# A change to a kernel

A Trainium2 kernel in Tile. Each change is traced through the code before it is run; then its result is given, and at the end why.

## The kernel

This version passes the check below. Lines that stand in the diff are not repeated here, as marked.

~~~python
from contextlib import ExitStack
import concourse.bass as bass
import concourse.tile as tile
from concourse import mybir
# ... lines 5 to 10 stand in the diff
PSUM = bass.MemoryType.PSUM
DRAM = bass.MemoryType.DRAM
P = 128
E = 256
KC = E // P
HD = 16
W = 64
TB = 512
NT = TB // P
NEG = -1.0e30
LOW = -3.0e38
EPS = 1e-5
@with_exitstack
def adaln_block_kernel(
    ctx: ExitStack,
    tc: tile.TileContext,
    x: bass.AP,
    w_qkv_t: bass.AP,
    w_out_t: bass.AP,
# ... lines 30 to 38 stand in the diff
):
    nc = tc.nc
# ... lines 41 to 51 stand in the diff
    xs = []
    for b in range(NB):
        xs.append(keep.tile([P, NT, E], F32, tag=f"x{b}", name=f"x{b}"))
    x_v = x.rearrange("(b t p) d -> b p t d", p=P, t=NT)
    out_v = out.rearrange("(b t p) d -> b p t d", p=P, t=NT)
    c_sb = const.tile([P, KC], F32, name="c_sb")
    wqkv = const.tile([P, KC, 3 * E], F32, name="wqkv")
    wo = const.tile([P, KC, E], F32, name="wo")
# ... lines 60 to 68 stand in the diff
    make_identity(nc, ident)
    eps_b = const.tile([P, 1], F32, name="eps_b")
    nc.vector.memset(eps_b, EPS)
    parity = const.tile([P, 2], F32, name="parity")
    by_parity = ident[:, :].rearrange("p (a t d) -> p t a d", t=2, d=HD)
    for par in range(2):
        nc.vector.tensor_reduce(parity[:, par : par + 1], by_parity[:, par], AX.XY, ALU.add)
    nc.vector.tensor_scalar(parity, parity, HD**-0.5, None, ALU.mult)
    mask = const.tile([P, 4, 2 * W], F32, name="mask")
    mask0 = const.tile([P, 4, 2 * W], F32, name="mask0")
    nc.gpsimd.memset(mask[0:W], 0.0)
    nc.gpsimd.affine_select(
        out=mask[0:W], in_=mask[0:W], compare_op=ALU.is_ge, fill=NEG, base=0,
        pattern=[[0, 4], [1, 2 * W]], channel_multiplier=-1,
    )
    nc.gpsimd.affine_select(
        out=mask[0:W], in_=mask[0:W], compare_op=ALU.is_ge, fill=NEG, base=W,
        pattern=[[0, 4], [-1, 2 * W]], channel_multiplier=1,
    )
# ... lines 88 to 103 stand in the diff
            st = pool.tile([P, 6], F32, tag="st", name="st")
            nc.vector.bn_stats(st, xb[:, t, :])
            nc.vector.bn_aggr(mv[:, t, :], st)
        yield
        nc.scalar.activation(rstd, mv[:, :, 1], AF.Sqrt, bias=eps_b[:, 0:1])
        nc.vector.reciprocal(rstd, rstd)
        xn = pool.tile([P, NT, E], F32, tag="xn", name="xn")
        for t in range(NT):
            nc.vector.tensor_scalar(
# ... lines 113 to 118 stand in the diff
            for t in range(NT):
                nc.tensor.transpose(ps[:, t, :], xn[:, t, k * P : (k + 1) * P], ident)
            nc.scalar.activation(
# ... lines 122 to 144 stand in the diff
        wmod = wm.tile([P, KC, 6 * E], F32, name="wmod")
        nc.sync.dma_start(out=c_sb, in_=c)
        nc.sync.dma_start(out=xs[0], in_=x_v[0])
        nc.sync.dma_start(out=wmod, in_=rows(w_mod))
        nc.sync.dma_start(out=wqkv, in_=rows(w_qkv_t))
        for b in range(1, NB):
            nc.sync.dma_start(out=xs[b], in_=x_v[b])
        nc.sync.dma_start(out=wo, in_=rows(w_out_t))
# ... lines 153 to 166 stand in the diff
        for v in range(6):
            for m in range(KC):
                for k in range(KC):
                    nc.tensor.matmul(
                        ps[:, v, m : m + 1],
                        lhsT=wmod[:, k, v * E + m * P : v * E + (m + 1) * P],
                        rhs=sc[:, k : k + 1],
                        start=(k == 0),
                        stop=(k == KC - 1),
                    )
        nc.vector.tensor_copy(mod, ps)
# ... lines 178 to 198 stand in the diff
        nc.vector.memset(ve_next[0:W], 0.0)
        def front(b):
            nonlocal k_before, ve_next
            yield from norm_t(wa, ps_mm, xs[b], 0, hT[b])
            qz = wa.tile([P, KC, TB // W, 2, W], F32, tag="qz", name="qz")
            kT = wa.tile([P, KC, W + TB], F32, tag="kT", name="kT")
            for m in range(KC):
                yield
                ps = ps_mm.tile([P, TB], F32, tag="mm", name="ps_q")
                for k in range(KC):
                    nc.tensor.matmul(
                        ps, lhsT=wqkv[:, k, m * P : (m + 1) * P], rhs=hT[b][:, k, :],
                        start=(k == 0), stop=(k == KC - 1),
                    )
                by_chunk = ps[:, :].rearrange("p (n q) -> p n q", q=W)
                nc.vector.tensor_scalar(qz[:, m, :, 0, :], by_chunk, parity[:, 0:1], None, ALU.mult)
                nc.scalar.mul(qz[:, m, :, 1, :], by_chunk, parity[:, 1:2])
            for m in range(KC):
                yield
                ps = ps_mm.tile([P, TB], F32, tag="mm", name="ps_k")
                for k in range(KC):
                    nc.tensor.matmul(
                        ps, lhsT=wqkv[:, k, E + m * P : E + (m + 1) * P], rhs=hT[b][:, k, :],
                        start=(k == 0), stop=(k == KC - 1),
                    )
                nc.scalar.copy(kT[:, m, W:], ps)
            if k_before is None:
                nc.vector.memset(kT[:, :, 0:W], 0.0)
            else:
                nc.vector.tensor_copy(kT[:, :, 0:W], k_before[:, :, TB:])
            k_before = kT
            window = []
            for t in range(NT):
                yield
                vo = wv.tile([P, E], F32, tag="vo", name="vo")
                ve, ve_next = ve_next, wv.tile([P, E], F32, tag="ve", name="ve")
                ps = ps_mm.tile([P, E], F32, tag="mm", name="ps_v")
                for k in range(KC):
                    nc.tensor.matmul(
                        ps, lhsT=hT[b][:, k, t * P : (t + 1) * P], rhs=wqkv[:, k, 2 * E :],
                        start=(k == 0), stop=(k == KC - 1),
                    )
                nc.scalar.copy(vo, ps)
                nc.vector.tensor_copy(ve[W:P], ps[0:W])
                nc.vector.tensor_copy(ve_next[0:W], ps[W:P])
                window += [ve, vo]
            heads[b] = qz, kT, window
        def attention(b, beside):
            qz, kT, window = heads.pop(b)
            oT = wa.tile([P, KC, TB], F32, tag="oT", name="oT")
            def softmax(half, m, r, state):
                s = ps_s.tile([P, 4, 2 * W], F32, tag="s", name="s")
                at = slice(32 * r, 32 * r + 32)
                for n in range(4):
                    ch = 4 * half + n
                    nc.tensor.matmul(
                        s[:, n, :],
                        lhsT=qz[at, m, ch].rearrange("p h q -> p (h q)"),
                        rhs=kT[at, m, ch * W : (ch + 2) * W],
                        start=True,
                        stop=True,
                    )
                sm = wa.tile([P, 4, 2 * W], F32, tag="sm", name="sm", bufs=3)
                nc.vector.tensor_tensor(sm, s, mask0 if b == 0 and half == 0 else mask, ALU.add)
                top = wa.tile([P, 4], F32, tag="top", name="top", bufs=4)
                nc.vector.tensor_reduce(top, sm, AX.X, ALU.max, negate=True)
                for n in range(4):
                    nc.scalar.activation(
                        sm[:, n, :], sm[:, n, :], AF.Exp, bias=top[:, n : n + 1],
                        accum_out=state["sum"][:, r, n : n + 1],
                    )
                return sm
            def values(half, m, r, p, state):
                pt = ps_t.tile([P, 4, P], F32, tag="pt", name="pt")
                for n in range(4):
                    nc.tensor.transpose(pt[:, n, :], p[:, n, :], ident)
                pT = wa.tile([P, 4, P], F32, tag="pT", name="pT")
                nc.vector.tensor_copy(pT, pt)
                if r == 0:
                    state["av"] = ps_av.tile([P, 4, 4, 2 * HD], F32, tag="av", name="av")
                g = m * P + 32 * r
                for n in range(4):
                    nc.tensor.matmul(
                        state["av"][:, r, n, :], lhsT=pT[:, n, :],
                        rhs=window[4 * half + n][:, g : g + 32],
                        start=True, stop=True,
                    )
                if r < 3:
                    return
                inv = wa.tile([P, 4, 4], F32, tag="inv", name="inv")
                nc.vector.reciprocal(inv, state["sum"])
                if m == 0:
                    state["o"][0] = wa.tile([P, 2, E], F32, tag="o", name="o")
                o = state["o"][0]
                for par in range(2):
                    src = slice(W * par, W * par + W)
                    av_v = state["av"][src].rearrange("p r (t u) d -> p u t r d", u=2)
                    inv_v = inv[src].rearrange("p r (t u) -> p u t r", u=2)
                    for u in range(2):
                        dst = o[W * u : W * u + W, :, m * P : (m + 1) * P]
                        dst = dst.rearrange("p t (r h d) -> p h t r d", h=2, d=HD)
                        nc.vector.tensor_tensor(
                            dst[:, par],
                            av_v[:, u, :, :, par * HD : (par + 1) * HD],
                            inv_v[:, u].unsqueeze(3).to_broadcast([W, 2, 4, HD]),
                            ALU.mult,
                        )
                if m == KC - 1:
                    ps = ps_mm.tile([P, KC, 2, P], F32, tag="mm", name="ps_o")
                    for k in range(KC):
                        for t in range(2):
                            nc.tensor.transpose(ps[:, k, t, :], o[:, t, k * P : (k + 1) * P], ident)
                    nc.scalar.copy(
                        oT[:, :, half * 2 * P : (half + 1) * 2 * P],
                        ps[:, :, :, :].rearrange("p k t q -> p k (t q)"),
                    )
            waiting = None
            for half in range(2):
                o_of = [None]
                for m in range(KC):
                    state = {"o": o_of}
                    state["sum"] = wa.tile([P, 4, 4], F32, tag="sum", name="sum")
                    for r in range(4):
                        p = softmax(half, m, r, state)
                        if waiting is not None:
                            values(*waiting)
                        waiting = (half, m, r, p, state)
                        for g in beside:
                            next(g, None)
            values(*waiting)
            for g in beside:
                for _ in g:
# ... lines 331 to 348 stand in the diff
                for k in range(KC):
                    nc.tensor.matmul(
                        ps[:, t].rearrange("p g e -> p (g e)"),
                        lhsT=hT[b][:, k, t * P : (t + 1) * P], rhs=wr[:, k, :],
                        start=(k == 0), stop=(k == KC - 1),
                    )
            gu = wa.tile([P, NT, 2, NE], F32, tag="gu", name="gu")
            nc.vector.tensor_copy(gu, ps)
            shape = [P, NT, NE]
            sr = sigmoid(wa, shape, gu[:, :, 0, :], "sr")
            nc.vector.tensor_tensor(sr, sr, gu[:, :, 0, :], ALU.mult)
            nc.vector.tensor_tensor(sr, sr, gu[:, :, 1, :], ALU.mult)
            nc.scalar.activation(sr, sr, AF.Abs)
            yield
            stat = wa.tile([P, 2, NT], F32, tag="stat", name="stat")
            nc.vector.tensor_reduce(stat[:, 0, :], sr, AX.X, ALU.max)
            nc.vector.tensor_tensor(
                sr, sr, stat[:, 0, :].unsqueeze(2).to_broadcast(shape), ALU.subtract
            )
            nc.scalar.activation(sr, sr, AF.Exp)
            yield
            nc.vector.tensor_reduce(stat[:, 1, :], sr, AX.X, ALU.add)
            nc.vector.reciprocal(stat[:, 1, :], stat[:, 1, :])
            nc.vector.tensor_tensor(
                sr, sr, stat[:, 1, :].unsqueeze(2).to_broadcast(shape), ALU.mult
            )
            biased = wa.tile([P, NT, NE + 8], F32, tag="biased", name="biased")
            nc.vector.memset(biased[:, :, NE:], LOW)
            nc.vector.tensor_tensor(
                biased[:, :, 0:NE], sr, bias_b[:, :].unsqueeze(1).to_broadcast(shape), ALU.add
            )
            top8 = wa.tile([P, NT, 8], F32, tag="top8", name="top8")
            found = wa.tile([P, NT, NE + 8], F32, tag="found", name="found")
            for t in range(NT):
                nc.vector.max(out=top8[:, t, :], in_=biased[:, t, 0:NE])
            nc.vector.memset(top8[:, :, TOPK:], LOW)
            for t in range(NT):
                nc.vector.match_replace(
                    out=found[:, t, :], in_to_replace=top8[:, t, :], in_values=biased[:, t, :],
# ... lines 388 to 412 stand in the diff
        ended = None
        for b in range(NB):
            beside = ([] if ended is None else [ended]) + ([front(b + 1)] if b + 1 < NB else [])
# ... lines 416 to 476 stand in the diff
        "w_out_t": a["L0_attn_w_out"].T,
# ... lines 478 to 488 stand in the diff
    nc = bacc.Bacc("TRN2", target_bir_lowering=False, num_devices=1)
    arrays, args = {}, {}
    for name, v in laid.items():
        v = np.ascontiguousarray(v)
        arrays[f"in_{name}"] = v
        args[name] = nc.dram_tensor(
            f"in_{name}", v.shape, mybir.dt.from_np(v.dtype), kind="ExternalInput"
        ).ap()
    shape = laid["x"].shape
    args["out"] = nc.dram_tensor("out_x", shape, F32, kind="ExternalOutput").ap()
    with tile.TileContext(nc) as tc:
        adaln_block_kernel(tc, **args)
    r = run_bass_kernel_spmd(nc, [arrays], core_ids=[0])
    return r.results[0]["out_x"].reshape(a["L0_attn_x"].shape)
~~~

## The check

Each version is built for the chip and then run in the instruction-level simulator with its race detector on. The run must end, and the outputs must be finite and agree with the reference within bounds. A version can fail by a data race, a semaphore race, a deadlock, NaN or inf, wrong values, a read of memory that it has not written, or a refusal by the build. The simulator fills memory that was never written with NaN and refuses most reads of bytes that still belong to an earlier tile. Tile gives a tile its slot at its first write; tiles of one tag take their slots in the order in which the code first writes them, while other ready work may be reordered; a deadlock over slots is found when the kernel is built.

## Change 1, to the kernel above

~~~diff
--- before.py
+++ after.py
@@ -5,6 +5,8 @@
 from concourse.masks import make_identity
 from concourse._compat import with_exitstack
 F32 = mybir.dt.float32
+BF16 = mybir.dt.bfloat16
+I32 = mybir.dt.int32
 AF = mybir.ActivationFunctionType
 ALU = mybir.AluOpType
 AX = mybir.AxisListType
@@ -30,9 +32,11 @@
     w_router_t: bass.AP,
     extra_scale: bass.AP,
     extra_bias: bass.AP,
-    w_gate_t: bass.AP,
-    w_up_t: bass.AP,
+    w_gu_t: bass.AP,
     w_down_t: bass.AP,
+    s_gate_t: bass.AP,
+    s_up_t: bass.AP,
+    s_down_t: bass.AP,
     c: bass.AP,
     w_mod: bass.AP,
     out: bass.AP,
@@ -41,11 +45,17 @@
     S = x.shape[0]
     NB = S // TB
     NE = extra_scale.shape[1]
-    NF = w_gate_t.shape[1]
     TOPK = 4
-    DI = 176
-    NR = NE * DI
-    NJ = -(-NF // P)
+    DI = w_gu_t.shape[2] // 2
+    DH = DI // 2
+    SH = s_gate_t.shape[1]
+    SJ = -(-SH // P)
+    RS = S + P
+    NBLK = S * TOPK // P + NE - 1
+    RW = E + 4
+    FAR = 1 << 20
+    BIG = 65536.0
+    assert RS * (NE + 1) < BIG and NBLK <= P
     const = ctx.enter_context(tc.tile_pool(name="const", bufs=1))
     keep = ctx.enter_context(tc.tile_pool(name="keep", bufs=1))
     dram = ctx.enter_context(tc.tile_pool(name="dram", bufs=1, space=DRAM))
@@ -60,9 +70,10 @@
     wr = const.tile([P, KC, 2 * NE], F32, name="wr")
     scale_b = const.tile([P, NE], F32, name="scale_b")
     bias_b = const.tile([P, NE], F32, name="bias_b")
-    wg = const.tile([P, KC, NF], F32, name="wg")
-    wu = const.tile([P, KC, NF], F32, name="wu")
-    wd = const.tile([P, NJ, E], F32, name="wd")
+    wd = const.tile([DH, 2, NE, E], F32, name="wd")
+    sg = const.tile([P, KC, SH], F32, name="sg")
+    su = const.tile([P, KC, SH], F32, name="su")
+    sd = const.tile([P, SJ, E], F32, name="sd")
     def rows(w):
         return w.rearrange("(k p) n -> p k n", p=P)
     ident = const.tile([P, P], F32, name="ident")
@@ -88,16 +99,52 @@
     nc.vector.tensor_copy(mask[W:P], mask[0:W])
     nc.vector.tensor_copy(mask0, mask)
     nc.vector.memset(mask0[:, 0, 0:W], NEG)
+    before = const.tile([P, P], BF16, name="before")
+    nc.gpsimd.memset(before, 1.0)
+    nc.gpsimd.affine_select(
+        out=before, in_=before, compare_op=ALU.is_gt, fill=0.0, base=0,
+        pattern=[[1, P]], channel_multiplier=-1,
+    )
+    ones_b = const.tile([P, P], BF16, name="ones_b")
+    nc.vector.memset(ones_b, 1.0)
+    place = const.tile([P, S // P, TOPK], I32, name="place")
+    nc.gpsimd.iota(
+        place, pattern=[[P * TOPK, S // P], [1, TOPK]], base=0, channel_multiplier=TOPK
+    )
+    first_i = const.tile([P, NE], I32, name="first_i")
+    nc.gpsimd.iota(first_i, pattern=[[-RS, NE]], base=int(BIG), channel_multiplier=0)
+    first = const.tile([P, NE], F32, name="first")
+    nc.vector.tensor_copy(first, first_i)
+    step_i = const.tile([P, S // P], I32, name="step_i")
+    nc.gpsimd.iota(step_i, pattern=[[P, S // P]], base=0, channel_multiplier=0)
+    step = const.tile([P, S // P], F32, name="step")
+    nc.vector.tensor_copy(step, step_i)
+    lane_i = const.tile([P, 1], I32, name="lane_i")
+    nc.gpsimd.iota(lane_i, pattern=[[0, 1]], base=0, channel_multiplier=1)
+    lane = const.tile([P, 1], F32, name="lane")
+    nc.vector.tensor_copy(lane, lane_i)
+    ones_e = const.tile([P, NE], F32, name="ones_e")
+    nc.vector.memset(ones_e, 1.0)
+    blank = const.tile([P, RW], F32, name="blank")
+    nc.vector.memset(blank, 0.0)
+    nc.gpsimd.iota(
+        blank[:, E:].bitcast(I32), pattern=[[0, RW - E]], base=FAR, channel_multiplier=0
+    )
+    coef = const.tile([P, S // P, TOPK], F32, name="coef")
+    taken = const.tile([P, NE], BF16, name="taken")
+    nc.vector.memset(taken, 0.0)
     mod = const.tile([P, 6, KC], F32, name="mod")
     hT = [keep.tile([P, KC, TB], F32, tag=f"hT{b}", name=f"hT{b}") for b in range(NB)]
-    coef = [dram.tile([NE, TB], F32, tag=f"coef{b}", name=f"coef{b}") for b in range(NB)]
+    slots = dram.tile([RS * NE + P, RW], F32, name="slots")
+    results = dram.tile([S * TOPK, E], F32, name="results")
+    nc.sync.dma_start(out=slots[RS * NE :, :], in_=blank)
     def sigmoid(pool, shape, src, tag):
         t = pool.tile(shape, F32, tag=tag, name=tag)
         nc.scalar.activation(t, src, AF.Exp, scale=-1.0)
         nc.vector.tensor_scalar(t, t, 1.0, None, ALU.add)
         nc.vector.reciprocal(t, t)
         return t
-    def norm_t(pool, psum, xb, half, dst):
+    def norm_t(pool, psum, xb, half, dst, normed=None):
         mv = pool.tile([P, NT, 2], F32, tag="mv", name="mv")
         rstd = pool.tile([P, NT], F32, tag="rstd", name="rstd")
         for t in range(NT):
@@ -113,6 +160,8 @@
                 xn[:, t, :], xb[:, t, :], mv[:, t, 0:1], rstd[:, t : t + 1],
                 ALU.subtract, ALU.mult,
             )
+        if normed is not None:
+            normed.append(xn)
         for k in range(KC):
             yield
             ps = psum.tile([P, NT, P], F32, tag="mm", name="ps_xt")
@@ -122,23 +171,6 @@
                 dst[:, k, :], ps[:, :, :].rearrange("p t q -> p (t q)"), AF.Identity,
                 bias=mod[:, 3 * half, k : k + 1], scale=mod[:, 3 * half + 1, k : k + 1],
             )
-    def add_gated(pool, psum, ps_y, half, xb, dst):
-        ys = pool.tile([P, KC, TB], F32, tag="ys", name="ys", bufs=1)
-        for k in range(KC):
-            nc.vector.tensor_scalar(
-                ys[:, k, :], ps_y[k], mod[:, 3 * half + 2, k : k + 1], None, ALU.mult
-            )
-        for t2 in range(NT // 2):
-            ps = psum.tile([P, 2, E], F32, tag="mm", name="ps_y")
-            for t in range(2):
-                for k in range(KC):
-                    nc.tensor.transpose(
-                        ps[:, t, k * P : (k + 1) * P],
-                        ys[:, k, (2 * t2 + t) * P : (2 * t2 + t + 1) * P],
-                        ident,
-                    )
-            at = slice(2 * t2, 2 * t2 + 2)
-            nc.vector.tensor_tensor(dst[:, at, :], ps, xb[:, at, :], ALU.add)
     with tc.tile_pool(name="wm", bufs=1) as wm, tc.tile_pool(
         name="ps_w", bufs=1, space=PSUM
     ) as ps_w:
@@ -153,14 +185,15 @@
         nc.sync.dma_start(out=wr, in_=rows(w_router_t))
         nc.sync.dma_start(out=scale_b, in_=extra_scale.to_broadcast([P, NE]))
         nc.sync.dma_start(out=bias_b, in_=extra_bias.to_broadcast([P, NE]))
-        nc.sync.dma_start(out=wg, in_=rows(w_gate_t))
-        nc.sync.dma_start(out=wu, in_=rows(w_up_t))
-        full = NF // P
+        nc.sync.dma_start(out=sg, in_=rows(s_gate_t))
+        nc.sync.dma_start(out=su, in_=rows(s_up_t))
+        full = SH // P
         nc.sync.dma_start(
-            out=wd[:, 0:full, :], in_=w_down_t[0 : full * P].rearrange("(j p) n -> p j n", p=P)
+            out=sd[:, 0:full, :], in_=s_down_t[0 : full * P].rearrange("(j p) n -> p j n", p=P)
         )
-        if NF % P:
-            nc.sync.dma_start(out=wd[0 : NF % P, full, :], in_=w_down_t[full * P : NF])
+        if SH % P:
+            nc.sync.dma_start(out=sd[0 : SH % P, full, :], in_=s_down_t[full * P : SH])
+        nc.sync.dma_start(out=wd, in_=w_down_t)
         sc = sigmoid(wm, [P, KC], c_sb, "sc")
         nc.vector.tensor_tensor(sc, sc, c_sb, ALU.mult)
         ps = ps_w.tile([P, 6, KC], F32, tag="mm", name="ps_mod")
@@ -178,21 +211,42 @@
         for half in range(2):
             one = mod[:, 3 * half + 1, :]
             nc.vector.tensor_scalar(one, one, 1.0, None, ALU.add)
-            gate = mod[:, 3 * half + 2, :]
-            sign = wm.tile([P, KC], F32, tag=f"sign{half}", name="sign")
-            size = wm.tile([P, KC], F32, tag=f"size{half}", name="size")
-            nc.vector.tensor_scalar(sign, gate, 0.0, 2.0, ALU.is_ge, ALU.mult)
-            nc.vector.tensor_scalar(sign, sign, -1.0, None, ALU.add)
-            nc.vector.tensor_scalar(size, gate, -1.0, None, ALU.mult)
-            nc.vector.tensor_tensor(size, size, gate, ALU.max)
-            nc.vector.tensor_scalar(size, size, 0.25, None, ALU.max)
-            nc.vector.tensor_tensor(gate, sign, size, ALU.mult)
+        sc_rows = wm.tile([P, KC, P], F32, name="sc_rows")
+        nc.vector.tensor_copy(sc_rows, sc[:, :].unsqueeze(2).to_broadcast([P, KC, P]))
+        ps = ps_w.tile([P, 2, E], F32, tag="mm", name="ps_gate")
+        for half in range(2):
+            v = 3 * half + 2
+            for k in range(KC):
+                nc.tensor.matmul(
+                    ps[:, half, :], lhsT=sc_rows[:, k, :], rhs=wmod[:, k, v * E : (v + 1) * E],
+                    start=(k == 0), stop=(k == KC - 1),
+                )
+        gate = const.tile([P, 2, E], F32, name="gate")
+        nc.vector.tensor_copy(gate, ps)
+        sign = wm.tile([P, 2, E], F32, name="sign")
+        size = wm.tile([P, 2, E], F32, name="size")
+        nc.vector.tensor_scalar(sign, gate, 0.0, 2.0, ALU.is_ge, ALU.mult)
+        nc.vector.tensor_scalar(sign, sign, -1.0, None, ALU.add)
+        nc.vector.tensor_scalar(size, gate, -1.0, None, ALU.mult)
+        nc.vector.tensor_tensor(size, size, gate, ALU.max)
+        nc.vector.tensor_scalar(size, size, 0.25, None, ALU.max)
+        nc.vector.tensor_tensor(gate, sign, size, ALU.mult)
+        def scaled(engine, w, half):
+            g = gate[0 : w.shape[0], half, :].unsqueeze(1).to_broadcast(list(w.shape))
+            engine.tensor_tensor(w, w, g, ALU.mult)
+        scaled(nc.vector, wo[:, :, :], 0)
+        for j in range(SJ):
+            scaled(nc.gpsimd, sd[0 : min(P, SH - j * P), j : j + 1, :], 1)
+        for c2 in range(2):
+            for e in range(0, NE, 4):
+                scaled(nc.gpsimd, wd[:, c2, e : e + 4, :], 1)
     with ExitStack() as actx:
         wa = actx.enter_context(tc.tile_pool(name="wa", bufs=2))
         wv = actx.enter_context(tc.tile_pool(name="wv", bufs=10))
         ps_mm = actx.enter_context(tc.tile_pool(name="ps_mm", bufs=3, space=PSUM))
         ps_s = actx.enter_context(tc.tile_pool(name="ps_s", bufs=2, space=PSUM))
         ps_t = actx.enter_context(tc.tile_pool(name="ps_t", bufs=2, space=PSUM))
+        wr_ = actx.enter_context(tc.tile_pool(name="wr_", bufs=6))
         ps_av = actx.enter_context(tc.tile_pool(name="ps_av", bufs=1, space=PSUM))
         k_before = None
         ve_next = wv.tile([P, E], F32, tag="ve", name="ve")
@@ -331,18 +385,28 @@
                     pass
             return oT
         def back(b, oT):
-            ps_a = []
-            for m in range(KC):
-                ps = ps_mm.tile([P, TB], F32, tag="mm", name="ps_a")
-                for k in range(KC):
-                    nc.tensor.matmul(
-                        ps, lhsT=wo[:, k, m * P : (m + 1) * P], rhs=oT[:, k, :],
-                        start=(k == 0), stop=(k == KC - 1),
-                    )
-                ps_a.append(ps)
-            add_gated(wa, ps_mm, ps_a, 0, xs[b], xs[b])
+            for t2 in range(NT // 2):
+                ps = ps_mm.tile([P, 2, E], F32, tag="mm", name="ps_a")
+                for t in range(2):
+                    at = (2 * t2 + t) * P
+                    for k in range(KC):
+                        nc.tensor.matmul(
+                            ps[:, t, :], lhsT=oT[:, k, at : at + P], rhs=wo[:, k, :],
+                            start=(k == 0), stop=(k == KC - 1),
+                        )
+                at = slice(2 * t2, 2 * t2 + 2)
+                nc.vector.tensor_tensor(xs[b][:, at, :], ps, xs[b][:, at, :], ALU.add)
             yield
-            yield from norm_t(wa, ps_mm, xs[b], 1, hT[b])
+            normed = []
+            yield from norm_t(wa, ps_mm, xs[b], 1, hT[b], normed)
+            row = [wr_.tile([P, TOPK, RW], F32, tag="row", name="row") for _ in range(NT)]
+            for t in range(NT):
+                nc.gpsimd.tensor_copy(
+                    row[t][:, :, 0:E], normed[0][:, t : t + 1, :].to_broadcast([P, TOPK, E])
+                )
+                nc.gpsimd.tensor_copy(
+                    row[t][:, :, E : E + 1].bitcast(I32), place[:, b * NT + t, :].unsqueeze(2)
+                )
             yield
             ps = ps_mm.tile([P, NT, 2, NE], F32, tag="mm", name="ps_r")
             for t in range(NT):
@@ -388,25 +452,55 @@
                     imm_value=-LOW,
                 )
             yield
-            cf = wa.tile([P, NT, 32], F32, tag="cf", name="cf")
-            nc.vector.memset(cf, 0.0)
+            chosen = wa.tile([P, NT, NE], BF16, tag="chosen", name="chosen")
             nc.vector.tensor_tensor(
-                found[:, :, 0:NE], found[:, :, 0:NE], biased[:, :, 0:NE], ALU.not_equal
-            )
+                chosen, found[:, :, 0:NE], biased[:, :, 0:NE], ALU.not_equal
+            )
+            tiles = wa.tile([P, NT, NE], BF16, tag="tiles", name="tiles")
+            nc.vector.tensor_copy(tiles[:, 0, :], taken)
+            for t in range(1, NT):
+                nc.vector.tensor_tensor(
+                    tiles[:, t, :], tiles[:, t - 1, :], chosen[:, t - 1, :], ALU.add
+                )
+            nc.vector.tensor_tensor(taken, tiles[:, NT - 1, :], chosen[:, NT - 1, :], ALU.add)
             nc.vector.tensor_tensor(
                 sr, sr, scale_b[:, :].unsqueeze(1).to_broadcast(shape), ALU.mult
             )
             nc.vector.tensor_scalar(sr, sr, 1.0, None, ALU.add)
-            nc.vector.tensor_tensor(cf[:, :, 0:NE], sr, found[:, :, 0:NE], ALU.mult)
             yield
-            ps = ps_mm.tile([P, P], F32, tag="mm", name="ps_c")
-            nc.tensor.transpose(ps, cf[:, :, :].rearrange("p t e -> p (t e)"), ident)
-            cT = wa.tile([P, P], F32, tag="cT", name="cT")
-            nc.vector.tensor_copy(cT, ps)
-            for t in range(NT):
-                nc.sync.dma_start(
-                    out=coef[b][:, t * P : (t + 1) * P], in_=cT[32 * t : 32 * t + NE, :]
-                )
+            ps = ps_mm.tile([P, NT, NE], F32, tag="mm", name="ps_p")
+            nc.tensor.matmul(ps, lhsT=before, rhs=chosen, start=True, stop=False)
+            nc.tensor.matmul(ps, lhsT=ones_b, rhs=tiles, start=False, stop=True)
+            key = wa.tile([P, NT, NE], F32, tag="key", name="key")
+            nc.vector.tensor_tensor(
+                key, first[:, :].unsqueeze(1).to_broadcast(shape), ps, ALU.subtract
+            )
+            nc.vector.tensor_tensor(key, key, chosen, ALU.mult)
+            keys = wa.tile([P, NT, 8], F32, tag="keys", name="keys")
+            for t in range(NT):
+                nc.vector.max(out=keys[:, t, :], in_=key[:, t, :])
+            at = wr_.tile([P, NT, TOPK], I32, tag="at", name="at", bufs=2)
+            nc.vector.tensor_scalar(at, keys[:, :, 0:TOPK], -1.0, BIG, ALU.mult, ALU.add)
+            yield
+            for t in range(NT):
+                for i in range(TOPK):
+                    nc.gpsimd.indirect_dma_start(
+                        out=slots[:, :],
+                        out_offset=bass.IndirectOffsetOnAxis(ap=at[:, t, i : i + 1], axis=0),
+                        in_=row[t][:, i, :],
+                        in_offset=None,
+                        bounds_check=RS * NE - 1,
+                    )
+            same = wa.tile([P, NT, TOPK, NE], F32, tag="same", name="same")
+            wide = [P, NT, TOPK, NE]
+            nc.vector.tensor_tensor(
+                same, key[:, :, :].unsqueeze(2).to_broadcast(wide),
+                keys[:, :, 0:TOPK].unsqueeze(3).to_broadcast(wide), ALU.is_equal,
+            )
+            nc.vector.tensor_tensor(
+                same, same, sr[:, :, :].unsqueeze(2).to_broadcast(wide), ALU.mult
+            )
+            nc.vector.tensor_reduce(coef[:, b * NT : (b + 1) * NT, :], same, AX.X, ALU.add)
         heads = {}
         for _ in front(0):
             pass
@@ -416,61 +510,192 @@
             ended = back(b, attention(b, beside))
         for _ in ended:
             pass
+        ps = ps_mm.tile([P, NE], F32, tag="mm", name="ps_n")
+        nc.tensor.matmul(ps, lhsT=ones_b, rhs=taken, start=True, stop=True)
+        count = wa.tile([P, NE], F32, tag="count", name="count")
+        nc.vector.tensor_copy(count, ps)
+        fill_at = const.tile([P, NE], I32, name="fill_at")
+        nc.vector.tensor_copy(fill_at, count)
+        more = wa.tile([P, NE, S // P], F32, tag="more", name="more")
+        wide = [P, NE, S // P]
+        nc.vector.tensor_tensor(
+            more, count[:, :].unsqueeze(2).to_broadcast(wide),
+            step[:, :].unsqueeze(1).to_broadcast(wide), ALU.is_gt,
+        )
+        blocks = wa.tile([P, NE], F32, tag="blocks", name="blocks")
+        nc.vector.tensor_reduce(blocks, more, AX.X, ALU.add)
+        end = wa.tile([P, NE], F32, tag="end", name="end")
+        nc.vector.tensor_tensor_scan(end, ones_e, blocks, 0.0, ALU.mult, ALU.add)
+        past = wa.tile([P, NE], F32, tag="past", name="past")
+        nc.vector.tensor_scalar(past, end, lane[:, 0:1], None, ALU.is_le)
+        of = wa.tile([P, 2], F32, tag="of", name="of")
+        nc.vector.tensor_reduce(of[:, 0:1], past, AX.X, ALU.add)
+        nc.vector.tensor_tensor(past, past, end, ALU.mult)
+        nc.vector.tensor_reduce(of[:, 1:2], past, AX.X, ALU.max)
+        nc.vector.tensor_tensor(of[:, 1:2], lane, of[:, 1:2], ALU.subtract)
+        nc.vector.tensor_scalar(of[:, 1:2], of[:, 1:2], float(P), None, ALU.mult)
+        begin = wa.tile([P, 1], F32, tag="begin", name="begin")
+        nc.vector.tensor_scalar(begin, of[:, 0:1], float(RS), None, ALU.mult)
+        nc.vector.tensor_tensor(of[:, 1:2], of[:, 1:2], begin, ALU.add)
+        nc.vector.tensor_scalar(of[:, 1:2], of[:, 1:2], float(RS * NE), None, ALU.min)
+        nc.vector.tensor_scalar(of[:, 0:1], of[:, 0:1], float(NE - 1), None, ALU.min)
+        ps = ps_mm.tile([1, 2, P], F32, tag="mm", name="ps_b")
+        for i in range(2):
+            nc.tensor.matmul(ps[:, i, :], lhsT=of[:, i : i + 1], rhs=ident, start=True, stop=True)
+        table = const.tile([1, 2, P], I32, name="table")
+        nc.vector.tensor_copy(table, ps)
     with ExitStack() as fctx:
+        wg = fctx.enter_context(tc.tile_pool(name="wg", bufs=1))
+        wx = fctx.enter_context(tc.tile_pool(name="wx", bufs=8))
         wf = fctx.enter_context(tc.tile_pool(name="wf", bufs=3))
-        wy = fctx.enter_context(tc.tile_pool(name="wy", bufs=2))
+        wy = fctx.enter_context(tc.tile_pool(name="wy", bufs=4))
+        ps_x = fctx.enter_context(tc.tile_pool(name="ps_x", bufs=2, space=PSUM))
         ps_g = fctx.enter_context(tc.tile_pool(name="ps_g", bufs=2, space=PSUM))
-        ps_y = fctx.enter_context(tc.tile_pool(name="ps_y", bufs=1, space=PSUM))
-        ps_m = fctx.enter_context(tc.tile_pool(name="ps_m", bufs=2, space=PSUM))
-        for b in range(NB):
-            y = [ps_y.tile([P, TB], F32, tag=f"y{k}", name=f"y{k}") for k in range(KC)]
-            def down(j, n, h):
-                for k in range(KC):
-                    nc.tensor.matmul(
-                        y[k], lhsT=wd[0:n, j, k * P : (k + 1) * P], rhs=h[0:n],
-                        start=(j == 0), stop=(j == NJ - 1),
-                    )
-            waiting = None
-            for j in range(NJ):
-                n = min(P, NF - j * P)
-                if j * P < NR:
-                    cb = wf.tile([P, TB], F32, tag="cb", name="cb", bufs=6)
-                    at = j * P
-                    while at < min(NR, (j + 1) * P):
-                        e = at // DI
-                        to = min((e + 1) * DI, (j + 1) * P, NR)
-                        nc.sync.dma_start(
-                            out=cb[at - j * P : to - j * P, :],
-                            in_=coef[b][e : e + 1, :].to_broadcast([to - at, TB]),
-                        )
-                        at = to
+        ps_h = fctx.enter_context(tc.tile_pool(name="ps_h", bufs=2, space=PSUM))
+        ps_y = fctx.enter_context(tc.tile_pool(name="ps_y", bufs=2, space=PSUM))
+        wgu = wg.tile([P, KC, NE, 2 * DI], F32, name="wgu")
+        nc.sync.dma_start(out=wgu, in_=w_gu_t.rearrange("(k p) e n -> p k e n", p=P))
+        def shared(b):
+            hs = wf.tile([P, SJ, TB], F32, tag="hs", name="hs", bufs=2)
+            for j in range(SJ):
+                n = min(P, SH - j * P)
                 pg = ps_g.tile([P, TB], F32, tag="g", name="pg")
-                pu = ps_g.tile([P, TB], F32, tag="u", name="pu")
-                for ps, w in ((pg, wg), (pu, wu)):
+                pu = ps_g.tile([P, TB], F32, tag="g", name="pu")
+                for ps, w in ((pg, sg), (pu, su)):
                     for k in range(KC):
                         nc.tensor.matmul(
                             ps[0:n], lhsT=w[:, k, j * P : j * P + n], rhs=hT[b][:, k, :],
                             start=(k == 0), stop=(k == KC - 1),
                         )
-                h = wf.tile([P, TB], F32, tag="h", name="h")
-                nc.scalar.activation(h[0:n], pg[0:n], AF.Silu)
-                nc.vector.tensor_tensor(h[0:n], h[0:n], pu[0:n], ALU.mult)
-                if j * P < NR:
-                    nc.vector.tensor_tensor(h[0:n], h[0:n], cb[0:n], ALU.mult)
-                if waiting is not None:
-                    down(*waiting)
-                waiting = (j, n, h)
-            down(*waiting)
-            yo = wy.tile([P, NT, E], F32, tag="yo", name="yo")
-            add_gated(wy, ps_m, y, 1, xs[b], yo)
-            nc.sync.dma_start(out=out_v[b], in_=yo)
+                nc.scalar.activation(hs[0:n, j, :], pg[0:n], AF.Silu)
+                nc.vector.tensor_tensor(hs[0:n, j, :], hs[0:n, j, :], pu[0:n], ALU.mult)
+            for t in range(NT):
+                ps = ps_y.tile([P, E], F32, tag="y", name="pz")
+                for j in range(SJ):
+                    n = min(P, SH - j * P)
+                    nc.tensor.matmul(
+                        ps, lhsT=hs[0:n, j, t * P : (t + 1) * P], rhs=sd[0:n, j, :],
+                        start=(j == 0), stop=(j == SJ - 1),
+                    )
+                nc.vector.tensor_tensor(xs[b][:, t, :], ps, xs[b][:, t, :], ALU.add)
+        def registers(engine, ap, high):
+            return nc.values_load_multi_w_load_instructions(
+                ap, engines=[engine], min_val=0, max_val=high,
+                skip_runtime_bounds_check_because="counts and minima keep them in range",
+            )[1]
+        SPE, PEE = mybir.EngineType.SP, mybir.EngineType.PE
+        for e0 in range(0, NE, 4):
+            ends = registers(SPE, fill_at[0:1, e0 : e0 + 4], S)
+            for i in range(4):
+                nc.sync.dma_start(
+                    out=slots[bass.ds(ends[i] + (e0 + i) * RS, P), :], in_=blank
+                )
+        rows_at, expert_of, xr, xT, h, hT2 = {}, {}, {}, {}, {}, {}
+        def load(b):
+            if b % 4 == 0:
+                n = min(4, NBLK - b)
+                for i, v in enumerate(registers(SPE, table[:, 1, b : b + n], RS * NE)):
+                    rows_at[b + i] = v
+            xr[b] = wx.tile([P, RW], F32, tag="xr", name="xr")
+            nc.sync.dma_start(out=xr[b], in_=slots[bass.ds(rows_at[b], P), :])
+        def turn(b):
+            ps = ps_x.tile([P, KC, P], F32, tag="x", name="px")
+            for k in range(KC):
+                nc.tensor.transpose(ps[:, k, :], xr[b][:, k * P : (k + 1) * P], ident)
+            xT[b] = wf.tile([P, KC, P], F32, tag="xT", name="xT")
+            nc.scalar.activation(
+                xT[b][:, 0, :], ps[:, 0, :], AF.Identity,
+                bias=mod[:, 3, 0:1], scale=mod[:, 4, 0:1],
+            )
+            nc.vector.tensor_scalar(
+                xT[b][:, 1, :], ps[:, 1, :], mod[:, 4, 1:2], mod[:, 3, 1:2], ALU.mult, ALU.add
+            )
+        def up(b):
+            if b % 4 == 0:
+                n = min(4, NBLK - b)
+                for i, v in enumerate(registers(PEE, table[:, 0, b : b + n], NE - 1)):
+                    expert_of[b + i] = v
+            e = expert_of[b]
+            ps = ps_g.tile([P, 2 * DI], F32, tag="g", name="pgu")
+            for k in range(KC):
+                nc.tensor.matmul(
+                    ps, lhsT=xT[b][:, k, :],
+                    rhs=wgu[:, k, bass.ds(e, 1), :].rearrange("p e n -> p (e n)"),
+                    start=(k == 0), stop=(k == KC - 1),
+                )
+            h[b] = wf.tile([P, DI], F32, tag="h", name="h")
+            nc.scalar.activation(h[b], ps[:, 0:DI], AF.Silu)
+            nc.vector.tensor_tensor(h[b], h[b], ps[:, DI:], ALU.mult)
+        def turn_h(b):
+            ps = ps_h.tile([DH, 2, P], F32, tag="h", name="ph")
+            for c2 in range(2):
+                nc.tensor.transpose(ps[:, c2, :], h[b][:, c2 * DH : (c2 + 1) * DH], ident)
+            hT2[b] = wf.tile([DH, 2, P], F32, tag="hT2", name="hT2")
+            nc.vector.tensor_copy(hT2[b], ps)
+        def down(b):
+            e = expert_of[b]
+            ps = ps_y.tile([P, E], F32, tag="y", name="py")
+            for c2 in range(2):
+                nc.tensor.matmul(
+                    ps, lhsT=hT2[b][:, c2, :],
+                    rhs=wd[:, c2, bass.ds(e, 1), :].rearrange("p e n -> p (e n)"),
+                    start=(c2 == 0), stop=(c2 == 1),
+                )
+            y = wy.tile([P, E], F32, tag="y", name="y")
+            nc.scalar.copy(y, ps)
+            nc.gpsimd.indirect_dma_start(
+                out=results[:, :],
+                out_offset=bass.IndirectOffsetOnAxis(
+                    ap=xr[b][:, E : E + 1].bitcast(I32), axis=0
+                ),
+                in_=y,
+                in_offset=None,
+                bounds_check=S * TOPK - 1,
+                oob_is_err=False,
+            )
+        def final(b):
+            got = wy.tile([P, NT, TOPK, E], F32, tag="got", name="got", bufs=2)
+            nc.sync.dma_start(
+                out=got,
+                in_=results[b * TB * TOPK : (b + 1) * TB * TOPK, :].rearrange(
+                    "(t p i) n -> p t i n", p=P, i=TOPK
+                ),
+            )
+            for t in range(NT):
+                for i in range(TOPK):
+                    nc.vector.scalar_tensor_tensor(
+                        xs[b][:, t, :], got[:, t, i, :], coef[:, b * NT + t, i : i + 1],
+                        xs[b][:, t, :], ALU.mult, ALU.add,
+                    )
+            nc.sync.dma_start(out=out_v[b], in_=xs[b])
+        AHEAD = 5
+        for b in range(AHEAD):
+            load(b)
+        shared(0)
+        shared(1)
+        for b in range(NBLK + 3):
+            if b + AHEAD < NBLK:
+                load(b + AHEAD)
+            if b < NBLK:
+                turn(b)
+            if 1 <= b <= NBLK:
+                up(b - 1)
+            if 2 <= b <= NBLK + 1:
+                turn_h(b - 2)
+            if 3 <= b:
+                down(b - 3)
+        shared(2)
+        final(0)
+        shared(3)
+        for b in range(1, NB):
+            final(b)
 def kernel(**inputs):
     import numpy as np
     import concourse.bacc as bacc
     from concourse.bass_utils import run_bass_kernel_spmd
     a = {k: np.asarray(v) for k, v in inputs.items()}
-    def by_input(experts, shared):
-        return np.concatenate([experts.reshape(-1, E), shared]).T
+    down = a["L0_ffn_Wd"].transpose(0, 2, 1)
+    by_half = down.reshape(down.shape[0], 2, -1, E)
     laid = {
         "x": a["L0_attn_x"].reshape(-1, E),
         "w_qkv_t": a["L0_attn_w_qkv"].T,
@@ -478,11 +703,11 @@
         "w_router_t": np.concatenate([a["L0_ffn_rg_w"], a["L0_ffn_ru_w"]]).T,
         "extra_scale": a["L0_ffn_extra_scale"].reshape(1, -1),
         "extra_bias": a["L0_ffn_extra_bias"].reshape(1, -1),
-        "w_gate_t": by_input(a["L0_ffn_Wg"], a["L0_ffn_Sg"]),
-        "w_up_t": by_input(a["L0_ffn_Wu"], a["L0_ffn_Su"]),
-        "w_down_t": np.concatenate(
-            [a["L0_ffn_Wd"].transpose(0, 2, 1).reshape(-1, E), a["L0_ffn_Sd"].T]
-        ),
+        "w_gu_t": np.concatenate([a["L0_ffn_Wg"], a["L0_ffn_Wu"]], axis=1).transpose(2, 0, 1),
+        "w_down_t": by_half.transpose(2, 1, 0, 3),
+        "s_gate_t": a["L0_ffn_Sg"].T,
+        "s_up_t": a["L0_ffn_Su"].T,
+        "s_down_t": a["L0_ffn_Sd"].T,
         "c": a["L0_c"].reshape(-1, P).T,
         "w_mod": a["L0_wmod"],
     }
~~~

### Trace

1. Hunks in order.
- Imports: `BF16`, `I32`.
- Signature and sizes: new weight arguments; `RS`, `NBLK`, `RW = 260`, `FAR`, `BIG`.
- `const` pool: `wd [DH,2,NE,E]`, `sg`, `su`, `sd` replace the dense weights.
- New constants `before`, `ones_b`, `place`, `first`, `step`, `lane`, `blank`, `coef`, `taken`; DRAM tiles `slots`, `results`; one DMA of `blank` to the tail of `slots`.
- `norm_t` hands out `xn`; `add_gated` goes.
- `wm` block: `gate` as rows through `ps_w` tag `mm`, multiplied into `wo`, `sd`, `wd`.
- Pool `wr_` (bufs 6; tags `row`, `at`).
- `back`: token-major projection, `row` tiles, ranks in `ps_p`, indirect scatter into `slots`, `coef`.
- After the loop: `count`, `fill_at`, `table`.
- `fctx`: `wgu`, four PSUM pools, register-offset DMAs and matmul operands, scatter into `results`, `final`.
- Host layouts.

2. Sizes. `shared(0..3)` implies NB = 4, S = 2048, RS = 2176. The assert gives NE + 1 ≤ 30; the loops in steps of 4 leave NE ≤ 28. NE and SH are not printed. With NE = 16, NBLK = 64 + 15 = 79; the old `DI = 176` gives DH = 88.

3. PSUM. In `actx` the pools hold 3 + 2 + 2 + 1 = 8 banks, and `ps_a` [P,2,256] fp32 is 2 KiB, one bank. In `fctx` there is one tag per pool at 2 bufs: 8 banks. `pgu` is 352 × 4 = 1408 B. In `ps_a` and `ps_gate` each group stops before the next `start=True` in the bank. The Trainium skill's page "PSUM — Partial Sum Buffer" says that first_mm clears bits and leaves data, so the finished half survives. The GpSimd instructions touch SBUF only; `key` takes a single PSUM input.

4. SBUF in `fctx`, per partition, at NE = 16. `wd` 32 KiB, `wgu` 44 KiB, `keep` 32 KiB, `got` 2 × 16 KiB, `wqkv` 6 KiB, `wx` 8 KiB, other `wf`/`wy`/`const` tiles about 25 KiB, plus `hs`, `sg`, `su`, `sd`, which scale with SH. That is about 180 KiB before the SH terms, against about 208 KiB. Without SH the total cannot be formed. In `actx`, `row` adds 6 × 4160 B while the dense `wg`, `wu` leave.

5. Gate. `lhsT=sc_rows[:, k, :]` repeats `sc` over all columns, so every partition of `ps` holds the gate vector. Scaling output columns of `wo`, `sd`, `wd` equals scaling the result. `sd[0 : min(P, SH - j * P), j]` covers only loaded rows, and `shared` reads the same rows. `wd[d, c2, e, :]` is row c2·DH + d of `down[e]`, matching `h[b][:, c2*DH:(c2+1)*DH]`.

6. Pool slots in `back`. Can `row` deadlock? `back(b)` takes four of six slots; `back(b+1)` runs beside a later attention, after every scatter of `back(b)` has been traced. Those scatters wait on `at`, which needs nothing from b+1. `xn` (bufs 2) is shared with `front`; its last reader, the `row` copies, is traced in the same generator step as the last transposes. No cycle arises. `row[t][:, :, E+1:RW]` is never written but is moved by the scatter; `turn` reads columns 0:256 and `down` column 256, so those three columns reach no arithmetic. They are under a DMA read all the same, as `in_=row[t][:, i, :]` does span all 260 columns. That is followed in step 7.

7. The unwritten `row` columns. The writers are `row[t][:, :, 0:E]` and `row[t][:, :, E : E + 1]`: columns 0 to 256. RW = 260, so 257 to 259 have no writer under the name `row`. In `back(0)` the four tiles take fresh slots of `wr_`. That space may have been used by the closed `wm` pool (`wmod` 12 KiB, `sign`, `size`, `sc_rows`) or never written; the addresses are not printed. In `back(1)` two tiles take slots 4 and 5, and the other two reuse slots of `back(0)`. Do the reused slots hold an earlier tile's bytes in columns 257 to 259? No earlier `row` wrote them either, so their state is what it was on the first trip: never written, or left by a `wm` tile. Either way the first scatter, b = 0, t = 0, i = 0, reads bytes that the kernel has not written under this tile. The check lists such a read as a failure. If they are never-written bytes, the simulator may hand NaN to the DMA, and the NaN travels to `slots` and `xr` columns 257 to 259 "on the way", unused.

8. Ranks. `before[p, j]` = 1 where j − p > 0, so the first matmul counts chosen tokens on lower partitions; `ones_b` on `tiles` adds earlier tiles. Per-partition counts stay ≤ 16, exact in bf16. `key` = 65536 − e·RS − rank is positive and distinct per expert; `at` = e·RS + rank, with rank ≤ 2047 < RS. Indices are unique within each DMA, as the page "DMA: Bandwidth & Descriptors" demands. `place` = 4·token + i matches the view `(t p i)` in `final`, and `coef` uses the same `keys` order.

9. Padding and table. The fill writes rows count..count+127 of expert e; count ≤ 2048 keeps this inside RS. Example: blocks 3, 2 give `end` = 3, 5. Lane 0: expert 0, row 0. Lane 4: `past` = 1, 0, expert 1, offset (4 − 3)·128 + 2176 = 2304. Lanes beyond the last block have sum NE and clip to RS·NE, the `blank` tail. Total blocks ≤ 64 + NE − 1, since the padding per expert is at most 127 rows. Every loaded row is a scattered or a blank row. Blank rows carry `FAR`, skipped through `oob_is_err=False`. All 8192 rows of `results` are written once.

10. DRAM order. `slots` and `results` are pool tiles, so scatter, fill and load are tracked per tile; no hand-written semaphore is added or removed. The fill and scatter rows are disjoint in any case.

11. Pipeline slots. `xr[b]` lives from trip b − 5 to `down(b)` in trip b + 3. In trip j, `load(j+5)` is traced while `xr[j-3..j+4]` are live: eight tiles, bufs 8. It waits for the scatter of `down(j-3)`, traced later in that trip. That scatter needs `turn_h(j-3)`, not the new load, so it is a stall on SP and no cycle. `shared` holds `pg` and `pu` in both `g` slots and frees them after the Silu and the multiply in turn. Whether the builder accepts register offsets on the matmul `rhs` the Trainium skill does not say.

12. Weighing. Index arithmetic, layouts and slots close. The one access certain on every schedule is the scatter's read of `row` columns 257 to 259, which no line writes; it comes in `back(0)`, ahead of all of `fctx`. A build refusal over registers or space would come earlier but is shown by no printed line. A pass is possible if the bytes are fresh and merely carried as unused NaN. The forecast is a refused read of unwritten or stale memory.

Verdict before the run: it reads memory that it has not written, or goes out of bounds (chance of passing: 36 in 100).

### Result

The version read memory that it had not written, or went out of bounds.

~~~text
RuntimeError: Attempt to read data for sbuf tensor row_1048 (id: 178) accessed memory that's partially uninitialized
~~~

## Trying a fix

Step 7 found it: the scatter reads all 260 columns of `row`, and columns 257 to 259 have no writer. `row_1048` is such a tile. The repair widens the `place` copy to `E:`, as `blank` already does, so `RW` and the layout of `slots` stay.

~~~diff
--- before.py
+++ after.py
@@ -406,5 +406,6 @@
                 )
                 nc.gpsimd.tensor_copy(
-                    row[t][:, :, E : E + 1].bitcast(I32), place[:, b * NT + t, :].unsqueeze(2)
+                    row[t][:, :, E:].bitcast(I32),
+                    place[:, b * NT + t, :].unsqueeze(2).to_broadcast([P, TOPK, RW - E]),
                 )
             yield
~~~

The two copies now write columns 0 to 255 and 256 to 259 of all four rows in each tile, so every scatter source is initialized. Column 256 keeps its value, and the spares reach no arithmetic. No tile or byte is added, and the build already passed. The risk is a fault that the early stop hid: a race or wrong index in the scatters, register-offset DMAs or `final`. A pass is more likely than not. Chance of passing: 75 in 100.

The patched version passed the check.

The run confirms that no second fault hid behind the first in the simulator; the patched version was not run on a chip. The patch removes the read that the check refuses, since the DMA's source is now wholly written, but it changes no value that the kernel uses. By the code the outputs are the same with and without it, so the patch only quiets the check. It keeps the whole change and costs three more written columns per row. `RW = E + 1` would mend it too, untested.

## Why change 1 failed

The rule comes from the check: in most reads of an SBUF tile, every byte read must have been written under that tile, and a DMA source counts. Before the change there was no `row` and no scatter; nothing moved rows with unwritten padding.

By the code, only the checker objects: the bytes travel to `slots` and `xr`, where `turn` reads columns 0 to 255 and `down` reads column 256. A chip was not run.

The trace in hindsight. Step 7 decided it. Step 3's "The GpSimd instructions touch SBUF only" is false: its indirect DMAs write DRAM `slots` and `results`; none touches PSUM, so that check still closes. Step 6's "`back(b+1)` runs beside a later attention" is false for the last block: `back(3)` runs alone in `for _ in ended` after the loop. It still comes after every scatter of `back(2)` in the trace, so the slot argument holds. The result settles the doubt of steps 7 and 12: the simulator refuses the DMA read and does not carry NaN. The build succeeded, which closes the space doubt of step 4 and the register-offset `rhs` doubt of step 11. Steps 2, 3 and 4 assumed NE = 16 or DI = 176, and step 7 lacked slot addresses. The trace named no second fault, and the patched version passed without showing one.

To carry over. When a change packs data and an index into a padded row tile and a DMA or any other instruction reads the whole row, add up the written column ranges against the columns read. Under this check, padding columns that a DMA reads from an SBUF tile need a writer under that tile or must be left out of the read, even if nothing later uses them.
